# A change to a kernel

A Trainium2 kernel in raw Bass. Each change is traced through the code before it is run; then its result is given, and at the end why.

## The inputs

From the reference program:

~~~python
kernel_name = 'mk_gnn_resnorm_d4_gnn_r8_18ac4e'
~~~

The reference program's inputs, by name, type and shape:

~~~text
x: float32 [6250, 96]
src: int32 [206250]
dst: int32 [206250]
edge_attr_32: float32 [206250, 32]
L0_gnn_qW: float32 [96, 96]
L0_gnn_kW: float32 [96, 96]
L0_gnn_vW: float32 [96, 96]
L1_gnn_We: float32 [32, 96]
L1_gnn_be: float32 [96]
L1_gnn_W1: float32 [96, 96]
L1_gnn_b1: float32 [96]
L1_gnn_W2: float32 [96, 96]
L1_gnn_b2: float32 [96]
L1_gnn_gamma: float32 [96]
L1_gnn_beta: float32 [96]
L2_gnn_W1_msg: float32 [96, 96]
L2_gnn_W1_edge: float32 [32, 96]
L2_gnn_W1_root: float32 [96, 96]
L2_gnn_b1: float32 [96]
L2_gnn_W2_msg: float32 [96, 96]
L2_gnn_W2_edge: float32 [32, 96]
L2_gnn_W2_root: float32 [96, 96]
L2_gnn_b2: float32 [96]
L3_gnn_W: float32 [96, 96]
L3_gnn_att_src: float32 [96]
L3_gnn_att_dst: float32 [96]
L3_gnn_bias: float32 [96]
~~~

## The kernel

This version passes the check below. Parts that the changes do not touch are left out, as marked.

~~~python
from contextlib import ExitStack
import numpy as np
import concourse.bass as bass
from concourse import mybir
F32 = mybir.dt.float32
BF16 = mybir.dt.bfloat16
I32 = mybir.dt.int32
U16 = mybir.dt.uint16
ALU = mybir.AluOpType
ACT = mybir.ActivationFunctionType
AX_X = mybir.AxisListType.X
P = 128
K = 4
U = 4
CH = P * K
G = 7
# ... lines 17 to 30 left out
        self.sem, self.names = sem, list(names)
    def give(self, instruction, name):
        assert name in self.names
        instruction.then_inc(self.sem, 1)
    def wait(self, eng, name, it, back=0):
# ... lines 36 to 52 left out
def build(nc, t, n_nodes, n_edges, D, DE):
    NT, NCH = padded_sizes(n_nodes, n_edges)
    NG = NT // G
    NROW = NT * P
    EP = NCH * CH
    EC = EP // P
    CHS = CH // 4
    QTR = EP // 4
# ... lines 61 to 64 left out
    TROW = NROW + P
    IB, PB = 11, 7
    SC = 1 << IB
    NCH0 = -(-(n_edges + n_nodes) // (CH * U)) * U
# ... lines 69 to 74 stand in the diff
        return (k - IB - 1) % 2
    assert P * SC >= EP0 and EP0 % SC == 0 and n_nodes + P < 0x7F00 - KEY0
    HW = D + 2
# ... lines 78 to 80 left out
    assert NTL <= 4 * 512
    assert TROW % P == 0 and D % HEADS == 0 and NT <= P and CH == 512
# ... lines 83 to 92 left out
    keep_row = scratch("keep_row", (EP,), BF16)
    neg_row = scratch("neg_row", (EP,), BF16)
    ad_row = scratch("ad_row", (EP,))
    adst_lin = scratch("adst_lin", (EP, 1))
    scan_out = scratch("scan_out", (EP + 6 * CHS + 1, D))
    scan_out3 = scratch("scan_out3", (EP + 1, HW))
    def bcast_row(ap1d, parts, n):
        return ap1d.rearrange("(a n) -> a n", a=1).to_broadcast([parts, n])
    with ExitStack() as top:
# ... lines 102 to 110 left out
        def keepb(name, shape, dt=F32):
            return top.enter_context(nc.sbuf_tensor(name, shape, dt))
        X = keepb("X", [P, NT, D])
        R = keepb("R", [P, NT, D])
        ident = keepb("ident", [P, P])
        ones_f = keepb("ones_f", [1, P])
        eps_col = keepb("eps_col", [P, 1])
        part_col = keepb("part_col", [P, 1])
        node_q = keepb("node_q", [P, NT])
        end_idx = keepb("end_idx", [P, NT], I32)
        start_idx = keepb("start_idx", [P, NT], I32)
        sum_idx = keepb("sum_idx", [P, NT], I32)
        span = keepb("span", [P, 3, NT])
        shut = keepb("shut", [P, 3, NT])
        flag = keepb("flag", [P, NT])
        src_cols = keepb("src_cols", [P, NCH * K + 2 * K], I32)
        src_tcols = keepb("src_tcols", [P, NTL + U * K], I32)
        dst0_cols = keepb("dst0_cols", [P, NTL0], I32)
        top_score = keepb("top_score", [P, NTL0])
# ... lines 130 to 135 stand in the diff
        Wyi, Wrc = keepb("Wyi", [D, 2 * D]), keepb("Wrc", [D, D])
        w96 = {n: keepb("w_" + n, [D, D]) for n in
               ("qW", "kW", "vW", "W1", "W2", "W1_msg", "W1_root", "W2_msg", "W2_root", "W")}
        we = {n: keepb("we_" + n, [P, K * D]) for n in ("We", "W1_edge", "W2_edge")}
        cols = {n: keepb("c_" + n, [D, 1]) for n in ("b1", "b2", "gamma", "beta")}
        rows = {n: keepb("r_" + n, [P, D]) for n in ("be", "l2b1", "l2b2", "bias")}
        att = keepb("att", [D, 2])
# ... lines 143 to 158 left out
            def sb(self, n, shape, dt=F32):
                return self.ctx.enter_context(nc.sbuf_tensor(f"{self.name}_{n}", shape, dt))
            def ps(self, n, shape):
                return self.ctx.enter_context(nc.psum_tensor(f"{self.name}_{n}", shape, F32))
            def sem(self, n):
                if self.group and not n.startswith("g"):
                    key = f"{self.group}_{n}"
                    if key not in group_sems:
                        group_sems[key] = top.enter_context(nc.semaphore(key))
                    self.used.append(group_sems[key])
                    return group_sems[key]
                return self.ctx.enter_context(nc.semaphore(f"{self.name}_{n}"))
# ... lines 171 to 174 left out
        def dve_layernorm(e, V, it, y, d, sq, s1, s2, out, y_step, act, out_free=lambda: None):
# ... lines 176 to 199 left out
        with Phase("prep", group="prep") as ph:
# ... lines 201 to 213 left out
            zero = ph.sb("zero", [P, HW])
# ... lines 215 to 223 left out
            before = ph.sb("before", [P, NT])
# ... lines 225 to 237 left out
            s_q, s_kv, s_z = ph.sem("q"), ph.sem("kv"), ph.sem("z")
            p_io, p_set, p_ident, p_node, p_mat, p_tail = (ph.sem("p_" + n) for n in ("io", "set", "ident", "node", "mat", "tail"))
            t_tr, t_mm, t_f = ph.sem("t_tr"), ph.sem("t_mm"), ph.sem("t_f")
            a_xT, a_tab, a_ff, a_row, a_le, a_cnt = (ph.sem("a_" + n) for n in ("xT", "tab", "ff", "row", "le", "cnt"))
            s_v, s_prev, s_st = ph.sem("v"), ph.sem("prev"), ph.sem("st")
            s_ready, s_fwd, s_up, s_cross, s_back, s_low = (ph.sem(n) for n in ("ready", "fwd", "up", "cross", "back", "low"))
            s_src, s_rel, s_keep, s_int, s_last, s_turn = (ph.sem(n) for n in ("src", "rel", "keep", "int", "last", "turn"))
# ... lines 245 to 250 left out
            T0 = R0 * SC // P
# ... lines 252 to 269 left out
            with nc.Block() as block:
                @block.sync
                def _(e):
                    e.dma_start(raw[0][:, 0:W], t["sort_src"]).then_inc(s_ld, 16)
                    e.dma_start(raw[1][:, 0:W], t["sort_dst"]).then_inc(s_ld, 16)
                    with nc.allow_non_contiguous_dma(reason="one element of each row"):
# ... lines 276 to 286 left out
                    e.dma_start(q_tab[NROW:TROW, :], zero[:, 0:D]).then_inc(s_z, 16)
                    e.dma_start(scan_out[EP + 6 * CHS:EP + 6 * CHS + 1, :], zero[0:1, 0:D]).then_inc(s_z, 16)
# ... lines 289 to 301 stand in the diff
                    e.dma_start(src_lin.rearrange("(p c) -> p c", c=SC), raw[0][R0:R0 + EP0 // SC, :]).then_inc(s_st, 16)
                    e.wait_ge(s_rel, 1)
                    e.dma_start(rel_row.rearrange("(p c) -> p c", c=SC), rel_b[R0:R0 + EP0 // SC, :]).then_inc(s_st, 16)
                    e.wait_ge(s_keep, 2)
                    e.dma_start(keep0_row.rearrange("(p c) -> p c", c=SC), keep0_b[R0:R0 + EP0 // SC, :]).then_inc(s_st, 16)
                    e.wait_ge(s_st, 48)
                @block.gpsimd
                def _(e):
                    e.iota(part_i[:, :], pattern=[[0, 1]], base=0, channel_multiplier=1).then_inc(p_io, 1)
                    e.memset(ident[:, :], 0.0).then_inc(p_ident, 1)
                    e.wait_ge(p_ident, 1)
                    e.affine_select(out=ident[:, :], in_=ident[:, :], compare_op=ALU.not_equal, fill=1.0, base=0,
# ... lines 314 to 322 left out
                    e.memset(zero[:, :], 0.0).then_inc(p_set, 1)
# ... lines 324 to 337 left out
                    for q in range(NT):
# ... lines 339 to 341 left out
                        e.indirect_dma_start(got_i[:, q % G, :], None, t["dst_pad"].rearrange("(r c) -> r c", c=CH),
                                             bass.IndirectOffsetOnAxis(row_i[:, q:q + 1], axis=0)).then_inc(row_got[q % G], 16)
                    e.wait_ge(a_cnt, NT)
                    e.tensor_scalar(tmp[:, :], in_row[:, :], 0.5, CH / 2, ALU.mult, ALU.add).then_inc(p_tail, 1)
                    e.tensor_scalar(row_f[:, :], row_f[:, :], float(CH), None, ALU.mult).then_inc(p_tail, 1)
# ... lines 347 to 349 left out
                    e.tensor_scalar(row_f[:, :], upto[:, 1:NT + 1], -1.0 - EP, None, ALU.add).then_inc(p_tail, 1)
# ... lines 351 to 355 left out
                    e.tensor_scalar(tmp[:, :], flag[:, :], -2.0 * EP, 2.0 * EP, ALU.mult, ALU.add).then_inc(p_tail, 1)
# ... lines 357 to 362 left out
                    e.tensor_scalar(row_f[:, :], row_f[:, :], float(EP), None, ALU.add).then_inc(p_tail, 1)
# ... lines 364 to 479 left out
                def _(e):
                    n_done = [0]
                    def then(ins):
                        n_done[0] += 1
                        ins.then_inc(s_v, 1)
                        e.wait_ge(s_v, n_done[0])
# ... lines 486 to 493 left out
                    words = A2[0][:, :].bitcast(U16)
# ... lines 495 to 563 left out
                    assert at == sorted_in[0]
                    e.wait_ge(s_ready, 2 * PB + 2)
                    words = A2[sorted_in[0]][:, :].bitcast(U16)
                    src_f = S2[0]
                    e.tensor_scalar(src_f[:, :], words[:, 1::2], -float(KEY0), None, ALU.add).then_inc(s_src, 1)
# ... lines 569 to 573 left out
                    e.tensor_tensor(keep0_b[:, 1:SC], src_f[:, 1:SC], src_f[:, 0:SC - 1], ALU.is_equal).then_inc(s_keep, 1)
                    e.wait_ge(s_prev, 16)
                    e.tensor_tensor(keep0_b[:, 0:1], src_f[:, 0:1], prev[:, :], ALU.is_equal).then_inc(s_keep, 1)
                    e.wait_ge(s_turn, 2)
# ... lines 578 to 585 stand in the diff
            pick = [ph.sb(f"pick{i}", [P, K, P]) for i in range(4)]
            rel = [ph.sb(f"rel{i}", [P, 2 * CH], BF16) for i in range(4)]
            KR = 5
# ... lines 589 to 599 left out
            s_init = ph.sem("init")
            s_rel = [ph.sem(f"rel{i}") for i in range(4)]
            s_keep = [ph.sem(f"mask{i}") for i in range(KR)]
            s_w = [ph.sem(f"w{u}") for u in range(U)]
            s_g = edge_got
            s_st = [ph.sem(f"st{u}") for u in range(U)]
            a_pick, v_prod, v_red, v_clip, v_pay, v_scan = (ph.sem("v_" + n) for n in ("pick", "prod", "red", "clip", "pay", "scan"))
# ... lines 607 to 623 left out
            keep_b = pf.sb("keep_b", [P, EC], BF16)
            neg_b = pf.sb("neg_b", [P, EC], BF16)
            s_dst, v_keep, s_kept = pf.sem("dst"), pf.sem("keep"), pf.sem("st")
            v_half, t_first, a_first, a_le, a_row, a_cnt, v_end = (pf.sem(n) for n in ("ld", "pe", "first", "le", "row", "cnt", "f"))
# ... lines 628 to 644 left out
            with nc.Block() as block:
                @block.sync
                def _(e):
                    def store(c):
                        e.wait_ge(a_out, c + 1)
                        e.dma_start(out_c[c], out[c % U][:, :, :].rearrange("p k d -> p (k d)")).then_inc(s_st[c % U], 16)
                    BEHIND = 13
                    for c in range(NCH0):
                        u = c % U
                        after(e, t_q, c - U + 1)
                        for k in range(K):
                            row = e.value_load(first_row[0:1, c * K + k:c * K + k + 1], min_val=0, max_val=TROW - P)
                            e.dma_start(window[u][:, k, :], q_tab[bass.ds(row, P), :]).then_inc(s_w[u], 16)
# ... lines 658 to 662 left out
                        if c == 3 * BEHIND:
                            e.wait_ge(v_keep, 2)
                            e.dma_start(keep_row.rearrange("(p c) -> p c", p=P), keep_b[:, :]).then_inc(s_kept, 16)
# ... lines 666 to 669 left out
                    for u in range(U):
                        e.wait_ge(s_st[u], 16 * (NCH0 // U))
                @block.gpsimd
                def _(e):
                    for c in range(NCH0):
                        i = c % RG0
                        after(e, v_pay, c - RG0 + 1)
                        for k in range(min(K, TILES0 - c * K)):
                            e.indirect_dma_start(got[i][:, k, :], None, kv_tab,
                                                 bass.IndirectOffsetOnAxis(dst_c[:, c * K + k:c * K + k + 1], axis=0)).then_inc(s_g[i], 16)
                        if GOT_AT <= c < GOT_AT + 2 * NT and (c - GOT_AT) % 2 == 0:
# ... lines 681 to 683 left out
                            e.indirect_dma_start(found[:, q % G, :], None, src_lin.rearrange("(r c) -> r c", c=CH),
                                                 bass.IndirectOffsetOnAxis(row_i[:, q:q + 1], axis=0)).then_inc(row_got[q % G], 16)
                    clear_ended(e)
                @block.tensor
                def _(e):
# ... lines 689 to 694 left out
                    def turn_back(c):
                        e.wait_ge(v_scan, c + 1)
                        after(e, a_out, c - 1)
                        for k in range(K):
                            ins = e.transpose(B[c % 2][:, k * PAY:(k + 1) * PAY], run[c % 3][:, k::K], ident[0:PAY, 0:PAY])
                        ins.then_inc(t_back, 1)
# ... lines 701 to 722 left out
                def _(e):
                    def scan(c):
                        e.wait_ge(t_fwd, c + 1)
                        e.wait_ge(s_keep[c // 2 % KR], 16 * (c // 2 // KR + 1))
                        after(e, v_scan, c)
                        after(e, t_back, c - 2)
                        at = c % 2 * CH
                        e.tensor_tensor_scan(run[c % 3][:, :], keep[c // 2 % KR][:, at:at + CH], M[c % 3][0:PAY, :], run[(c + 2) % 3][:, CH - 1:CH],
                                             ALU.mult, ALU.add).then_inc(v_scan, 1)
                    def masks():
                        e.wait_ge(s_dst, 32)
                        e.tensor_tensor(keep_b[:, :], dst_i[:, :], prev_i[:, :], ALU.is_equal).then_inc(v_keep, 1)
                        e.wait_ge(v_keep, 1)
                        e.tensor_scalar(neg_b[:, :], keep_b[:, :], -NEG, NEG, ALU.mult, ALU.add).then_inc(v_keep, 1)
                    def ends():
                        e.wait_ge(a_cnt, NT)
                        e.tensor_scalar(in_row[:, :], in_row[:, :], 0.5, CH / 2 - 1, ALU.mult, ALU.add).then_inc(v_end, 1)
                        e.wait_ge(v_end, 1)
                        e.scalar_tensor_tensor(upto[:, :], row_f[:, :], float(CH), in_row[:, :], ALU.mult, ALU.add).then_inc(v_end, 1)
                        e.wait_ge(v_end, 2)
# ... lines 743 to 752 stand in the diff
                        if c == LAST:
                            for b in range(LAST - SL, LAST):
                                scan(b)
# ... lines 756 to 764 left out
                        e.scalar_tensor_tensor(score[s][:, :, :], raw_score(c), -10.0,
                                               top_score[:, c * K:(c + 1) * K].unsqueeze(2).to_broadcast([P, K, HEADS]),
# ... lines 767 to 780 left out
                def _(e):
                    def to_out(c):
                        e.wait_ge(t_back, c + 1)
                        if c >= U:
                            e.wait_ge(s_st[c % U], 16 * (c // U))
                        e.activation(out[c % U][:, :, :], B[c % 2][:, 0:K * PAY].rearrange("p (k d) -> p k d", k=K), ACT.Copy).then_inc(a_out, 1)
# ... lines 787 to 797 left out
                    def keep_in(j):
                        after(e, v_scan, 2 * (j - KR) + 2)
                        e.dma_start(keep[j % KR][:, :], keep_c[j:j + 1].to_broadcast([PAY, 2 * CH])).then_inc(s_keep[j % KR], 16)
# ... lines 801 to 819 left out
                    e.activation(first_f[:, :], first_row[0:1, 0:NTL0:K], ACT.Copy).then_inc(a_first, 1)
# ... lines 821 to 854 left out
        with Phase("n2", group="node") as ph:
# ... lines 856 to 862 left out
            V = ph.steps("V", ["den", "rden", "res", "y"] + LN + ["biased"])
            A = ph.steps("A", ["ln_std"])
            s_g, got_before, s_o = node_got, list(node_got_before), ph.sem("o")
            zero = ph.sb("zero", [P, EC])
            lo, hi, past = ph.sb("lo", [P, NT]), ph.sb("hi", [P, NT]), ph.sb("past", [P, 3, NT])
            rem, low_f, low_i = ph.sb("rem", [P, NT]), ph.sb("low_f", [P, NT]), ph.sb("low_i", [P, NT], I32)
            v_idx = ph.sem("own")
            s_z, s_zd = ph.sem("z"), ph.sem("zd")
            with nc.Block() as block:
                @block.sync
                def _(e):
                    e.wait_ge(s_z, 1)
                    e.dma_start(adst_lin.rearrange("(p r) d -> p (r d)", p=P), zero[:, :]).then_inc(s_zd, 16)
                    e.wait_ge(s_zd, 16)
                @block.gpsimd
                def _(e):
                    for it in range(NG):
                        V.wait(e, "res", it, 2)
                        for g in range(G):
                            e.indirect_dma_start(agg[it % 2][:, g, :], None, scan_out0,
                                                 bass.IndirectOffsetOnAxis(end0_idx[:, it * G + g:it * G + g + 1], axis=0)).then_inc(s_g[it % 2], 16)
                    clear_ended(e)
                @block.vector
                def _(e):
                    e.memset(zero[:, :], 0.0).then_inc(s_z, 1)
# ... lines 888 to 890 left out
                    for j in range(3):
                        e.tensor_scalar(past[:, j, :], hi[:, :], float(EDGES[j]), None, ALU.is_ge).then_inc(v_idx, 1)
                    e.wait_ge(v_idx, 5)
                    for j in range(3):
                        e.scalar_tensor_tensor(span[:, j, :], lo[:, :], float(EDGES[j]), past[:, j, :], ALU.is_lt, ALU.mult).then_inc(v_idx, 1)
# ... lines 896 to 941 left out
        def edge_pass(name, relu, mask_row, op0, op1, edge_w, root=None):
            with Phase(name, group="edge") as ph:
# ... lines 944 to 957 left out
                s_init = ph.sem("init")
# ... lines 959 to 961 left out
                s_st = [ph.sem(f"st{i}") for i in range(3)]
# ... lines 963 to 971 left out
                with nc.Block() as block:
                    @block.sync
                    def _(e):
# ... lines 975 to 981 left out
                        def store(s):
                            e.wait_ge(v_back, s + 1)
                            e.dma_start(out_c[s], out[s % 3][:, :, :].rearrange("p k d -> p (k d)")).then_inc(s_st[s % 3], 16)
# ... lines 985 to 1025 left out
                    def _(e):
# ... lines 1027 to 1046 left out
                        def scan(s):
                            e.wait_ge(v_fwd, s + 1)
                            e.wait_ge(s_mask[s // 2 % RM], 64 * (s // 2 // RM + 1))
                            after(e, v_scan, s)
                            after(e, v_back, s - 2)
                            at = s % 2 * W2
                            for j in range(3):
                                ins = e.tensor_tensor_scan(run[s % 3][:, j, :], mask[s // 2 % RM][:, at:at + W2], F[s % 2][:, j * W2:(j + 1) * W2],
                                                           run[(s + 2) % 3][:, j, W2 - 1:W2], op0, op1)
                            ins.then_inc(v_scan, 1)
# ... lines 1057 to 1115 left out
        with Phase("n3", group="node") as ph:
# ... lines 1117 to 1133 left out
            t_mean, v_mean = ph.sem("V"), ph.sem("H")
# ... lines 1135 to 1223 left out
            with Phase("n3b", group="prep") as p2:
# ... lines 1225 to 1230 left out
                s_st = [p2.sem(n) for n in ("q", "kv")]
                v_yT, v_spread, v_mv, v_rstd, v_shift, v_tab = (p2.sem(n) for n in ("p_io", "p_set", "p_node", "p_mat", "p_tail", "s_v"))
# ... lines 1233 to 1236 left out
                with nc.Block() as block:
# ... lines 1238 to 1267 left out
                    def _(e):
# ... lines 1269 to 1271 left out
                        def moments_of(it):
                            i = it % 2
                            after(e, a_std, it - 1)
                            for h, (lo, hi) in enumerate(HALVES):
# ... lines 1276 to 1278 left out
                                ins.then_inc(v_spread, 1)
                            for h, (lo, hi) in enumerate(HALVES):
                                e.wait_ge(v_spread, 2 * it + h + 1)
# ... lines 1282 to 1284 left out
                        def scaled(it):
# ... lines 1286 to 1292 left out
                            if it > 1:
                                e.wait_ge(s_st[i], 16 * (it // 2))
# ... lines 1295 to 1306 left out
                    def _(e):
                        for it in range(NG):
                            e.wait_ge(v_tab, 2 * it + 2)
                            e.dma_start(x_tab[cols_of(it), :].rearrange("(g p) d -> p g d", p=P), tab[it % 2][:, :, :]).then_inc(s_st[it % 2], 16)
                        for i in range(2):
                            e.wait_ge(s_st[i], 16 * len(range(i, NG, 2)))
        for i in range(2):
            node_got_before[i] += 16 * G * len(range(i, NG, 2))
        edge_pass("e2a", False, neg_row, ALU.add, ALU.max, we["W1_edge"], root=(Wrc, rows["l2b1"], rstd_all))
# ... lines 1316 to 1321 stand in the diff
            s_st = [ph.sem(n) for n in ("a_r1", "a_h2")]
            v_sum, v_conv = ph.sem("v_h"), ph.sem("v_bn")
            carried, s_carried, v_carry = ph.sb("carried", [P, 3, D]), ph.sem("carried"), ph.sem("v_carry")
            t_tr, t_mm, a_xT, a_tab = ph.sem("t_tr"), ph.sem("t_m1"), ph.sem("a_hT"), ph.sem("a_std")
            with nc.Block() as block:
# ... lines 1327 to 1331 left out
                def _(e):
                    e.wait_ge(s_carried, 16)
                    bridge_maxima(e, bridge, carried, 0, v_carry)
                    for it in range(NG):
# ... lines 1336 to 1340 left out
                        e.wait_ge(v_sum, it + 1)
                        after(e, t_tr, it - 1)
# ... lines 1343 to 1348 stand in the diff
                        i = it % 2
                        e.wait_ge(v_conv, it + 1)
                        after(e, a_xT, it - 1)
                        for g in range(G):
                            ins = e.transpose(XP[i][0:D, g * P:(g + 1) * P], conv[i][:, g, :], ident[:, :])
# ... lines 1354 to 1361 left out
                def _(e):
                    for it in range(NG):
# ... lines 1364 to 1367 left out
                        if it > 1:
                            e.wait_ge(s_st[i], 16 * (it // 2))
                        e.activation(tab[i][:, :, :], O[i][:, 0:G * P].rearrange("p (g c) -> p g c", c=P)[:, :, 0:D], ACT.Copy).then_inc(a_tab, 1)
# ... lines 1371 to 1376 stand in the diff
                    for i in range(2):
                        e.wait_ge(s_st[i], 16 * len(range(i, NG, 2)))
# ... lines 1379 to 1382 left out
        with Phase("n6", group="node") as ph:
# ... lines 1384 to 1387 left out
            WT, w_ext = ph.sb("WT", [D, D]), ph.sb("w_ext", [D + 1, HW])
# ... lines 1389 to 1392 left out
            s_st = [ph.sem(n) for n in ("o", "own")]
# ... lines 1394 to 1396 left out
            LAG = 3
            by_tile = lambda o: o[:, 0:G * P].rearrange("p (g c) -> p g c", c=P)
            with nc.Block() as block:
                @block.gpsimd
                def _(e):
                    def ends(it):
                        after(e, v_sum, it - 1)
                        for g in range(G):
                            q = it * G + g
                            e.indirect_dma_start(agg[it % 2][:, g, :], None, scan_out, bass.IndirectOffsetOnAxis(sum_idx[:, q:q + 1], axis=0)).then_inc(s_g[it % 2], 16)
                    def starts(it):
                        e.wait_ge(a_ad, it + 1)
                        for g in range(G):
                            q = it * G + g
                            e.indirect_dma_start(adst_lin, bass.IndirectOffsetOnAxis(start_idx[:, q:q + 1], axis=0), adst[:, q:q + 1],
                                                 None, bounds_check=EP - 1, oob_is_err=False).then_inc(s_sc, 16)
# ... lines 1413 to 1419 stand in the diff
                def _(e):
                    def head(it):
# ... lines 1422 to 1466 left out
                def _(e):
                    e.transpose(TP[0][0:D, 0:D], w96["W"][:, :], ident[0:D, 0:D]).then_inc(t_w, 1)
                    e.wait_ge(a_w, 1)
                    e.matmul(O[0][0:D, 0:2], WT[:, :], att[:, :], start=True, stop=True).then_inc(t_w, 1)
# ... lines 1471 to 1485 left out
                def _(e):
# ... lines 1487 to 1490 left out
                    def table(it):
# ... lines 1492 to 1497 left out
                        e.activation(adst[:, tiles_of(it)], o[:, :, D + 1], ACT.Copy).then_inc(a_ad, 1)
                        if it > 1:
                            e.wait_ge(s_st[i], 16 * (it // 2))
# ... lines 1501 to 1507 left out
                    e.activation(WT[:, :], TP[0][0:D, 0:D], ACT.Copy).then_inc(a_w, 1)
# ... lines 1509 to 1519 left out
                def _(e):
                    e.dma_start(carried[:, :, :], carried_rows.to_broadcast([P, 3, D])).then_inc(s_carried, 16)
                    for it in range(NG):
                        e.wait_ge(a_tab, it + 1)
                        e.dma_start(h_tab[cols_of(it), :].rearrange("(g p) d -> p g d", p=P), tab[it % 2][:, :, :]).then_inc(s_st[it % 2], 16)
                    for i in range(2):
                        e.wait_ge(s_st[i], 16 * len(range(i, NG, 2)))
        for i in range(2):
            node_got_before[i] += 16 * G * len(range(i, NG, 2))
        with Phase("e3", group="edge") as ph:
            NI, BT = NCH // U, U * K
            s_passed = ph.sem("passed")
# ... lines 1532 to 1539 stand in the diff
            ad_t = ph.sb("ad_t", [BT, P])
            neg_t = ph.sb("neg_t", [BT, P], BF16)
            z = ph.sb("z", [BT, P])
            zl = ph.sb("zl", [BT, P])
            own = ph.sb("own", [BT, P])
# ... lines 1545 to 1561 left out
            WT = ph.ps("WT", [P, 512])
            s_init, s_row = ph.sem("init"), ph.sem("row")
            s_keep, s_first, s_spread, v_spread, t_carry = (ph.sem(n) for n in ("mask0", "mask1", "mask2", "v_scan", "t_attr"))
            s_g, got_before = edge_got, list(edge_got_before)
            s_st = [ph.sem(f"st{u}") for u in range(U)]
            T = [ph.steps(f"T{u}", ["fwd", "back"]) for u in range(U)]
            A = [ph.steps(f"A{u}", ["msg", "out"]) for u in range(U)]
            V = [ph.steps(f"V{u}", ["top", "add", "scan"]) for u in range(U)]
            H = ph.steps("H", [f"hold{u}" for u in range(U)] + ["exp"])
            TB = ph.steps("TB", ["scores", "last", "carry", "weights"])
            VB = ph.steps("VB", ["z", "leaky", "own", "open", "carry0", "openrow", "carry", "rm0", "rm", "before", "w", "d",
                                  "high", "rest", "mid", "mid32", "low"])
            ad_b = ad_row.rearrange("(b t e) -> b t e", t=BT, e=P)
# ... lines 1575 to 1580 stand in the diff
                return not isinstance(it, int) or (it - 1) * U + u >= lag
            def lagging(u, lag):
                v, back = behind(u, lag)
                return v, back + 1
            with nc.Block() as block:
                @block.sync
                def _(e):
                    pm = lambda ap: ap.rearrange("(p c) -> p c", p=P)
# ... lines 1589 to 1595 stand in the diff
                        v, back = lagging(u, 1)
                        A[v].wait(e, "out", it, back)
                        e.dma_start(out_c[bass.ds(it * U + (u - 1 - U), 1)].rearrange("a p x -> (a p) x"),
                                    out[v][:, :, :].rearrange("p k d -> p (k d)")).then_inc(s_st[v], 16)
                    def body(it):
                        VB.wait(e, "d", it, 1)
                        e.dma_start(ad_t[:, :], ad_b[bass.ds(it, 1)].rearrange("a t e -> (a t) e")).then_inc(s_row, 16)
                        e.dma_start(neg_t[:, :], neg_b[bass.ds(it, 1)].rearrange("a t e -> (a t) e")).then_inc(s_row, 16)
                        for u in range(U):
# ... lines 1605 to 1617 stand in the diff
                        for q in range(c * K, min(c * K + K, TILES)):
                            k = q % K
                            e.indirect_dma_start(got[c % RG][:, k, :], None, h_tab, bass.IndirectOffsetOnAxis(src_tcols[:, q:q + 1], axis=0)).then_inc(s_g[c % RG], 16)
                    clear_ended(e)
                @block.tensor
                def _(e):
                    def turn_back(it, u):
                        v, back = lagging(u, 1)
                        V[v].wait(e, "scan", it, back)
                        w, back2 = lagging(u, 3)
                        A[w].wait(e, "out", it, back2)
                        for k in range(K):
                            ins = e.transpose(B[v % 2][:, k * HW:(k + 1) * HW], run[v % 2][:, k::K], ident[0:HW, 0:HW])
                        T[v].give(ins, "back")
                    def step(it, u):
# ... lines 1633 to 1636 left out
                        V[v].wait(e, "scan", it, back)
# ... lines 1638 to 1646 left out
                    def batch(it):
                        H.wait(e, f"hold{U - 1}", it)
                        TB.give(e.transpose(ST, hold[:, :, D + 1], ident[:, :]), "scores")
                        VB.wait(e, "open", it)
                        e.sem_inc(s_passed, 1)
                        e.transpose(CT[:, 0:BT], own[:, P - 1:P], ident[0:BT, 0:BT])
                        TB.give(e.transpose(CT[:, BT:2 * BT], opened[:, :], ident[0:BT, 0:BT]), "last")
                        VB.wait(e, "carry", it)
                        e.sem_inc(s_passed, 1)
                        TB.give(e.transpose(PV, carry[:, 0:BT], ident[0:1, 0:1]), "carry")
                        VB.wait(e, "rm", it)
                        e.transpose(WT[:, BT:2 * BT], rm[:, 1:P + 1], ident[0:BT, 0:BT])
                        H.wait(e, "exp", it)
                        e.sem_inc(s_passed, 1)
                        TB.give(e.transpose(WT[:, 0:BT], wd[:, 0, :], ident[0:BT, 0:BT]), "weights")
                    def body(it):
                        if not isinstance(it, int) or it > 0:
# ... lines 1664 to 1703 stand in the diff
                        x, back3 = lagging(u, 3)
                        A[v].wait(e, "msg", it, back)
                        T[v].wait(e, "fwd", it, back)
                        V[w].wait(e, "scan", it, back2)
                        T[x].wait(e, "back", it, back3)
                        p, q = v % 2, w % 2
                        V[v].give(e.tensor_tensor_scan(run[p][:, :], Z[p][0:HW, :], msg[p][:, :], run[q][:, CH - 1:CH], ALU.mult, ALU.add), "scan")
                    def step(it, u):
# ... lines 1712 to 1715 left out
                        V[u].give(e.tensor_copy(emsg[u % 2][:, :, DN], WT[:, BT + u * K:BT + (u + 1) * K]), "top")
                        V[u].give(e.tensor_tensor(emsg[u % 2][:, :, 0:DN], hold[:, u * K:(u + 1) * K, 0:DN],
                                                  WT[:, u * K:(u + 1) * K].unsqueeze(2).to_broadcast([P, K, DN]), ALU.mult), "add")
# ... lines 1719 to 1728 left out
                        VB.give(e.tensor_tensor_scan(own[:, :], neg_t[:, :], zl[:, :], NEG, ALU.add, ALU.max), "own")
# ... lines 1730 to 1737 left out
                        VB.give(e.tensor_tensor(z[:, :], rm[:, 0:P], neg_t[:, :], ALU.add), "before")
# ... lines 1739 to 1747 left out
                    def body(it):
                        for u in range(U):
                            if not isinstance(it, int) or it > 0:
# ... lines 1751 to 1759 stand in the diff
                        v, back = lagging(u, 1)
                        T[v].wait(e, "back", it, back)
                        wait_stored(e, s_st[v], it, back)
                        A[v].give(e.activation(out[v][:, :, :], B[v % 2][:, 0:K * HW].rearrange("p (k d) -> p k d", k=K), ACT.Copy), "out")
                    def step(it, u):
                        v, back = lagging(u, 2)
                        T[u].wait(e, "fwd", it, 1)
                        V[v].wait(e, "scan", it, back)
                        A[u].give(e.activation(msg[u % 2][:, :], M[u % 2][0:HW, :], ACT.Copy), "msg")
                        if summed(it, u, 1):
                            to_out(it, u)
                    def body(it):
                        for u in range(U):
# ... lines 1773 to 1775 left out
                            if c * K < TILES:
                                e.wait_ge(s_g[c % RG], landed(c))
                            V[u].wait(e, "add", it, 1)
                            H.give(e.activation(hold[:, u * K:(u + 1) * K, :], got[c % RG][:, :, :], ACT.Copy), f"hold{u}")
# ... lines 1780 to 1788 stand in the diff
            m2, mx = ph.sb("m2", [P, G]), ph.sb("mx", [P, G])
            ex = [ph.sb(f"ex{i}", [P, 2, G]) for i in range(2)]
            den, part = ph.sb("den", [P, G]), ph.sb("part", [P, 2, G])
            own = [ph.sb(f"own{i}", [P, G, D]) for i in range(2)]
# ... lines 1793 to 1798 left out
            s_own = ph.sem("own")
            F = ph.steps("V", ["edge_max", "or_none", "top", "edge_z", "own_z"])
# ... lines 1801 to 1806 left out
            with nc.Block() as block:
                @block.gpsimd
                def _(e):
                    for it in range(NG):
                        S.wait(e, "edges", it, 2)
                        for g in range(G):
                            e.indirect_dma_start(agg[it % 2][:, g, :], None, scan_out3,
                                                 bass.IndirectOffsetOnAxis(end_idx[:, it * G + g:it * G + g + 1], axis=0)).then_inc(s_g[it % 2], 16)
                    clear_ended(e)
                @block.vector
                def _(e):
# ... lines 1818 to 1829 left out
                    def shares(it):
# ... lines 1831 to 1838 left out
                        A.wait(e, "own", it, 1)
                        S.wait(e, "edges", it, 1)
                        W.give(e.tensor_tensor(part[:, :, :], w[:, :, :], den[:, :].unsqueeze(1).to_broadcast([P, 2, G]), ALU.mult), "share")
                    def sums(it):
# ... lines 1843 to 1847 left out
                        A.wait(e, "own", it)
# ... lines 1849 to 1869 left out
                    e.tensor_tensor(z2[:, :], asrc[:, :], adst[:, :], ALU.add).then_inc(s_own, 1)
# ... lines 1871 to 1890 left out
                def _(e):
                    def store(it):
                        O.wait(e, "out", it)
                        e.dma_start(t["out"][it * (G * P):(it + 1) * (G * P), :].rearrange("(g p) d -> p g d", p=P), X[:, it * G:(it + 1) * G, :]).then_inc(s_o, 16)
# ... lines 1895 to 1927 left out
def kernel(**inputs):
# ... lines 1929 to 1931 left out
    n_nodes, D = x.shape
    n_edges, DE = attr.shape
    NT, NCH = padded_sizes(n_nodes, n_edges)
# ... lines 1935 to 1965 left out
~~~

## The check

Each version is built for the chip and then run in the instruction-level simulator with its race detector on. The run must end, and the outputs must be finite and agree with the reference within bounds. A version can fail by a data race, a semaphore race, a deadlock, NaN or inf, wrong values, a read of memory that it has not written, or a refusal by the build. The simulator fills memory that was never written with NaN and refuses most reads of bytes that still belong to an earlier tile.

## Change 1, to the kernel above

~~~diff
--- before.py
+++ after.py
@@ -69,6 +69,7 @@
     NTL0 = NCH0 * K
     EP0 = NCH0 * CH
     KEY0 = 0x3000
+    FILLED3 = -(-n_edges // CH) * CH
     sorted_in = [(IB * (IB + 1) // 2) % 2]
     first_out = (sorted_in[0] + IB - 1) % 2
     def cross_in(k):
@@ -130,6 +131,7 @@
         first_row = keepb("first_row", [1, NTL0], I32)
         end0_idx = keepb("end0_idx", [P, NT], I32)
         asrc = keepb("asrc", [P, NT])
+        still = keepb("still", [P, EC])
         adst = keepb("adst", [P, NT])
         rstd_all = keepb("rstd_all", [P, NT])
         mean_m = keepb("mean_m", [D, D])
@@ -289,13 +291,15 @@
                     for j in range(6):
                         e.dma_start(scan_out[EP + j * CHS:EP + (j + 1) * CHS, :], zero[:, 0:D]).then_inc(s_z, 16)
                     e.dma_start(scan_out3[EP:EP + 1, :], zero[0:1, :]).then_inc(s_z, 16)
+                    for r in range(FILLED3, EP, P):
+                        e.dma_start(scan_out3[r:r + P, :], zero[:, :]).then_inc(s_z, 16)
                     e.wait_ge(p_set, 1 + len(we))
                     for dst, src in loads:
                         e.dma_start(dst, src).then_inc(s_w, 16)
                     e.wait_ge(s_w, 16 * len(loads))
                     e.wait_ge(s_q, 16 * NG)
                     e.wait_ge(s_kv, 16 * NG)
-                    e.wait_ge(s_z, 144)
+                    e.wait_ge(s_z, 144 + 16 * ((EP - FILLED3) // P))
                     e.wait_ge(s_src, 1)
                     e.dma_start(prev[1:P, 0:1], S2[0][0:P - 1, SC - 1:SC]).then_inc(s_prev, 16)
                     e.wait_ge(s_int, 1)
@@ -578,8 +582,6 @@
                     words = S2[1][:, :].bitcast(U16)
                     e.tensor_copy(dst0_cols[:, :], words[:, 2 * T0:2 * (T0 + NTL0):2])
                     e.tensor_scalar(first_row[:, :], words[0:1, 2 * T0 + 1:2 * (T0 + NTL0):2], -float(KEY0), None, ALU.add)
-                    then(e.tensor_scalar(top_score[:, :], words[:, 2 * T0:2 * (T0 + NTL0):2], float(n_nodes), 10010.0, ALU.is_lt, ALU.mult))
-                    then(e.tensor_scalar(top_score[:, :], top_score[:, :], -10000.0, None, ALU.add))
         with Phase("e0", group="edge") as ph, Phase("find0", group="node") as pf:
             QL, SL, RG0 = 3, 3, RG
             dst_c = dst0_cols
@@ -743,10 +745,13 @@
                         e.tensor_scalar(end0_idx[:, :], upto[:, :], 0.0, None, ALU.max).then_inc(v_end, 1)
                         e.wait_ge(v_end, 3)
                     e.memset(run[2][:, :], 0.0).then_inc(s_init, 1)
+                    e.tensor_scalar(top_score[:, :], dst0_cols[:, :], float(n_nodes), 10010.0, ALU.is_lt, ALU.mult).then_inc(s_init, 1)
                     e.memset(half_col[:, :], NCH0 / 2 - 1).then_inc(v_half, 1)
                     e.memset(one_col[:, :], 1.0).then_inc(v_half, 1)
-                    e.wait_ge(s_init, 1)
+                    e.wait_ge(s_init, 2)
                     e.tensor_scalar(minus_p[:, :], part_col[:, :], -1.0, None, ALU.mult).then_inc(v_half, 1)
+                    e.tensor_scalar(top_score[:, :], top_score[:, :], -10000.0, None, ALU.add).then_inc(s_init, 1)
+                    e.wait_ge(s_init, 3)
                     LAST = NCH0 - 1
                     for c in range(NCH0):
                         s = c % 2
@@ -1316,6 +1321,8 @@
         with Phase("n4", group="node") as ph:
             agg, both, conv, tab = ([ph.sb(f"{n}{i}", [P, G, D]) for i in range(2)] for n in ("agg", "both", "conv", "tab"))
             bridge = ph.sb("bridge", [P, G, D])
+            keep_b, zeros = ph.sb("keep_b", [P, EC], BF16), ph.sb("zeros", [P, EC])
+            s_keep, v_still = ph.sem("own"), ph.sem("V")
             XP = [ph.ps(f"XP{i}", [P, 1024]) for i in range(2)]
             O = [ph.ps(f"O{i}", [P, 1024]) for i in range(2)]
             s_g, got_before = node_got, list(node_got_before)
@@ -1343,6 +1350,11 @@
                         e.scalar_tensor_tensor(conv[i][:, :, :], both[i][:, :, :], 0.01, both[i][:, :, :], ALU.mult, ALU.max).then_inc(v_conv, 1)
                         if it + 1 < NG:
                             bridge_maxima(e, bridge, carried, it + 1, v_carry)
+                    e.memset(zeros[:, :], 0.0).then_inc(v_still, 1)
+                    e.wait_ge(s_keep, 16)
+                    e.wait_ge(v_still, 1)
+                    e.tensor_tensor_scan(still[:, :], keep_b[:, :], zeros[:, :], 1.0, ALU.mult, ALU.add).then_inc(v_still, 1)
+                    e.wait_ge(v_still, 2)
                 @block.tensor
                 def _(e):
                     for it in range(NG):
@@ -1371,6 +1383,7 @@
                 @block.sync
                 def _(e):
                     e.dma_start(carried[:, :, :], carried_rows.to_broadcast([P, 3, D])).then_inc(s_carried, 16)
+                    e.dma_start(keep_b[:, :], keep_row.rearrange("(p c) -> p c", p=P)).then_inc(s_keep, 16)
                     for it in range(NG):
                         e.wait_ge(a_tab, it + 1)
                         e.dma_start(x_tab[cols_of(it), :].rearrange("(g p) d -> p g d", p=P), tab[it % 2][:, :, :]).then_inc(s_st[it % 2], 16)
@@ -1413,7 +1426,7 @@
                     for it in range(NG + LAG):
                         if it < NG:
                             ends(it)
-                        if it >= LAG:
+                        if LAG <= it < NG + LAG - 1:
                             starts(it - LAG)
                     clear_ended(e)
                 @block.vector
@@ -1532,8 +1545,6 @@
             first = ph.sb("first", [P, EC])
             keep_b = ph.sb("keep_b", [P, EC], BF16)
             ad_e = ph.sb("ad_e", [P, EC])
-            still = ph.sb("still", [P, EC])
-            zeros = ph.sb("zeros", [P, EC])
             row = ph.sb("row", [1, P])
             got = [ph.sb(f"got{u}", [P, K, HW]) for u in range(RG)]
             hold = ph.sb("hold", [P, BT, HW])
@@ -1575,6 +1586,9 @@
             neg_b = neg_row.rearrange("(b t e) -> b t e", t=BT, e=P)
             out_c = scan_out3[0:EP, :].rearrange("(c p k) d -> c p (k d)", p=P, k=K)
             TILES = -(-n_edges // P)
+            LEFT = -(-TILES // K) - (NI - 1) * U
+            assert 0 < LEFT <= U
+            BEYOND = (NI, LEFT) if LEFT < U else (NI + 1, 0)
             def landed(c):
                 return got_before[c % RG] + 16 * sum(max(0, min(K, TILES - a * K)) for a in range(c % RG, c + 1, RG))
             def summed(it, u, lag):
@@ -1589,7 +1603,7 @@
                     e.dma_start(keep_b[:, :], pm(keep_row)).then_inc(s_keep, 16)
                     e.wait_ge(starts_put, 16 * G * NG)
                     e.dma_start(first[:, :], adst_lin.rearrange("(p c) d -> p (c d)", p=P)).then_inc(s_first, 16)
-                    e.wait_ge(v_spread, 5)
+                    e.wait_ge(v_spread, 4)
                     e.dma_start(pm(ad_row), ad_e[:, :]).then_inc(s_spread, 16)
                     e.wait_ge(s_spread, 16)
                     def store(it, u):
@@ -1605,13 +1619,16 @@
                             if summed(it, u, 1):
                                 store(it, u)
                     loop(e, NI, body, apart=4)
+                    for u in range(LEFT):
+                        store(NI, u)
+                    store(*BEYOND)
                     for u in range(U):
-                        store(NI, u)
-                    store(NI + 1, 0)
-                    for u in range(U):
-                        e.wait_ge(s_st[u], 16 * NI)
+                        e.wait_ge(s_st[u], 16 * (NI if u < LEFT else NI - 1))
                 @block.gpsimd
                 def _(e):
+                    for q in range((NG - 1) * G, NT):
+                        e.indirect_dma_start(adst_lin, bass.IndirectOffsetOnAxis(start_idx[:, q:q + 1], axis=0), adst[:, q:q + 1],
+                                             None, bounds_check=EP - 1, oob_is_err=False).then_inc(starts_put, 16)
                     for c in range(NCH):
                         if c >= RG:
                             H.wait(e, f"hold{(c - RG) % U}", (c - RG) // U)
@@ -1664,40 +1681,38 @@
                             for u in range(U):
                                 step(it, u)
                         batch(it)
-                    e.wait_ge(v_spread, 2)
+                    e.wait_ge(v_spread, 1)
                     e.transpose(small[0:1, 0:P], still[:, EC - 1:EC], ident[:, :])
                     e.transpose(small[0:1, P:2 * P], ad_e[:, EC - 1:EC], ident[:, :]).then_inc(t_carry, 1)
+                    e.wait_ge(v_spread, 3)
+                    e.transpose(WT[:, 0:1], row[:, :], ident[0:1, 0:1]).then_inc(t_carry, 1)
                     e.wait_ge(v_spread, 4)
-                    e.transpose(WT[:, 0:1], row[:, :], ident[0:1, 0:1]).then_inc(t_carry, 1)
-                    e.wait_ge(v_spread, 5)
-                    e.wait_ge(s_init, 9)
+                    e.wait_ge(s_init, 8)
                     loop(e, NI, body, apart=4)
-                    for u in range(U):
+                    for u in range(LEFT):
                         step(NI, u)
-                    turn_back(NI + 1, 0)
+                    turn_back(*BEYOND)
                 @block.vector
                 def _(e):
                     e.memset(run[1][:, :], 0.0).then_inc(s_init, 1)
                     e.memset(carry[:, :], 0.0).then_inc(s_init, 1)
                     e.memset(sel[:, :, :], 0.0).then_inc(s_init, 1)
                     e.memset(parts[:, :], 0.0).then_inc(s_init, 1)
-                    e.memset(zeros[:, :], 0.0).then_inc(s_init, 1)
                     e.memset(row[:, :], 0.0).then_inc(s_init, 1)
-                    e.wait_ge(s_init, 6)
+                    e.wait_ge(s_init, 5)
                     for at in (0, 32, 64):
                         e.tensor_copy(sel[at:at + BT, :, 0:DN], ident[at:at + BT, at:at + BT].unsqueeze(2).to_broadcast([BT, BT, DN])).then_inc(s_init, 1)
                     e.wait_ge(s_keep, 16)
-                    e.tensor_tensor_scan(still[:, :], keep_b[:, :], zeros[:, :], 1.0, ALU.mult, ALU.add).then_inc(v_spread, 1)
                     e.wait_ge(s_first, 16)
                     e.tensor_tensor_scan(ad_e[:, :], keep_b[:, :], first[:, :], 0.0, ALU.mult, ALU.add).then_inc(v_spread, 1)
                     e.wait_ge(t_carry, 1)
                     e.tensor_copy(row[:, 1:P], small[0:1, P:2 * P - 1]).then_inc(v_spread, 1)
-                    e.wait_ge(v_spread, 3)
+                    e.wait_ge(v_spread, 2)
                     e.tensor_tensor_scan(row[:, 1:P], small[0:1, 0:P - 1], row[:, 1:P], 0.0, ALU.mult, ALU.add).then_inc(v_spread, 1)
                     e.wait_ge(t_carry, 2)
                     e.scalar_tensor_tensor(ad_e[:, :], still[:, :], WT[:, 0:1], ad_e[:, :], ALU.mult, ALU.add).then_inc(v_spread, 1)
-                    e.wait_ge(v_spread, 5)
-                    e.wait_ge(s_init, 9)
+                    e.wait_ge(v_spread, 4)
+                    e.wait_ge(s_init, 8)
                     def scan(it, u):
                         v, back = lagging(u, 1)
                         w, back2 = lagging(u, 2)
@@ -1751,9 +1766,9 @@
                                 step(it, u)
                         batch(it)
                     loop(e, NI, body, apart=4)
-                    for u in range(U):
+                    for u in range(LEFT):
                         step(NI, u)
-                    scan(NI + 1, 0)
+                    scan(*BEYOND)
                 @block.scalar
                 def _(e):
                     def to_out(it, u):
@@ -1780,9 +1795,9 @@
                         VB.wait(e, "d", it)
                         H.give(e.activation(wd[:, :, :], wd[:, :, :], ACT.Exp), "exp")
                     loop(e, NI, body, apart=4)
-                    for u in range(U):
+                    for u in range(LEFT):
                         step(NI, u)
-                    to_out(NI + 1, 0)
+                    to_out(*BEYOND)
         with Phase("n7", group="node") as ph:
             agg = [ph.sb(f"agg{i}", [P, G, HW]) for i in range(2)]
             z2, no_edge = ph.sb("z2", [P, NT]), ph.sb("no_edge", [P, NT])
~~~

### Trace

1. The diff, hunk by hunk.
   - `FILLED3 = -(-n_edges // CH) * CH`: a row bound, a multiple of 512.
   - `still` becomes a lasting [P, EC] fp32 SBUF tensor.
   - prep sync: zero rows `FILLED3..EP` of `scan_out3`, and a larger `s_z` wait.
   - prep vector: two `then(...)` writes of `top_score` go.
   - e0 vector: `top_score` is built from `dst0_cols`, with `s_init` counts 2 and 3.
   - n4 allocations: `keep_b`, `zeros`, `s_keep = ph.sem("own")`, `v_still = ph.sem("V")`.
   - n4 vector: memset and scan into `still`. n4 sync: a load of `keep_row`.
   - n6 gpsimd: the last `starts` group is not issued.
   - e3 allocations: local `still` and `zeros` go; `LEFT` and `BEYOND` are added.
   - e3 sync: `v_spread` 4, shorter tail stores, new `s_st` totals.
   - e3 gpsimd: the last scatter group, on `starts_put`.
   - e3 tensor, vector, scalar: counts shifted, tails cut to `LEFT` plus `BEYOND`.

2. Prefill. `FILLED3` and `EP = NCH * CH` are both multiples of 512, so steps of P=128 end exactly at EP. `scan_out3` has EP+1 rows, so nothing runs out of bounds. `zero` is [P, HW], as wide as the rows. The old count is 1 + 1 + 6 + 1 = 9 DMAs = 144. Each extra trip adds 16, and there are `(EP - FILLED3) // P` trips. The wait is for the total, so it also orders these writes before later phases.

3. Removed `top_score` writes. What goes with them? `then` carries `e.wait_ge(s_v, n_done[0])`, the only printed completion waits after the bare `tensor_copy(dst0_cols...)` and `tensor_scalar(first_row...)`. Both outputs are read early in e0: `dst_c` by the gpsimd gathers, `first_row` by `value_load`. Between them lies only the end of `nc.Block()`. If that boundary merely joined sequencers, this would be a race, since the Trainium skill's PSUM page says a sequencer instruction does not wait for engine completion, while a drain does. The Block's closing code is not printed. No printed line shows the race to be certain; this remains an open risk. A hidden waiter on the final `s_v` value also cannot be excluded, though none is visible.

4. `top_score` in e0. `dst0_cols` holds the same words as int32, and node numbers are far below 2^24, so `is_lt` gives the same result. Counts: `run[2]` memset 1, first write 2, `wait_ge(s_init, 2)`, second write 3, `wait_ge(s_init, 3)`. The same-engine read after write is covered twice. The reader `raw_score(c)` with `top_score[...]` is on the same vector queue, behind the last wait. Any waiter on `s_init` at 1 is still met by the memset.

5. `still` in n4. Who writes `keep_row`? e0 sync stores it after `v_keep` 2, long before. The load increments `s_keep` to 16; vector waits for 16 and for `v_still` 1 (zeros), scans with initial 1.0, then waits for 2. Operands and initial value match the removed e3 scan. Does "own" or "V" collide in n4? Its printed semaphores are a_r1, a_h2, v_h, v_bn, carried, v_carry, t_tr, t_m1, a_hT, a_std: neither appears. "own" served n2 and "V" served n2 and n3; the e2a edge pass lies between n3 and n4. The body of `clear_ended` is left out, but the names are registered through `self.used`, as every reused node name is.

6. Space. `still` now adds 4·EC bytes in each phase before e3, and n4 also takes 6·EC. e3 itself loses 4·EC for `zeros`. With EC at most about 2048 this could be 8 KiB lasting. The sizes of the left-out buffers are not shown, so no total can be formed.

7. Scatter split. n6 trips: `it` from 3 to NG+1, groups 0..NG-2. e3 adds `q` from `(NG-1)*G` to NT-1, G transfers. Total 16·G·NG, if `s_sc` and `starts_put` are one semaphore; their binding is left out, but e3 already waited on `starts_put` for transfers issued as `s_sc`. The removed `e.wait_ge(a_ad, it + 1)` guarded the last `adst` group. ACT writes that group and afterwards gives the last `a_tab`, for which n6 sync waits at trip NG-1; ACT is strict FIFO, then comes the phase end. `adst` lasts across phases. Zeroing of `adst_lin` finished at n2's `wait_ge(s_zd, 16)`. The sync load of `first` waits for the total, so it sees every scatter. The new DMAs wait on nothing, hence no cycle with sync.

8. e3 counts. `s_init`: five memsets (run, carry, sel, parts, row), wait 5, three copies, 8. `v_spread`: `ad_e` 1; tensor waits 1 and gives `t_carry` 1; row copy 2; wait 2; row scan 3; tensor waits 3 and gives `t_carry` 2; final `ad_e` 4; sync, tensor and vector wait 4. Tensor reads `still` without a wait, but n4's `wait_ge(v_still, 2)` closed it phases earlier. The former wait at 2 needed both scans; now 1 means exactly `ad_e`.

9. Tail. `TILES` in chunks is C = ceil(n_edges/512), and `LEFT = C - (NI-1)*4`. Take LEFT=2: `store(NI,0)` writes chunk (NI-1)·4-1, `store(NI,1)` chunk (NI-1)·4, `store(NI,2)` chunk (NI-1)·4+1 = C-1. The first unwritten row is C·512 = `FILLED3`. With LEFT=4, `BEYOND=(NI+1,0)` gives chunk NI·4-1, the old ending.

10. Are tail waits still met? With LEFT=2, vector `scan(NI,2)` concerns v=1: `msg` and `fwd` of v=1 came from `step(NI,1)` on scalar and tensor, and the preceding scan came in vector's `step(NI,1)`. Tensor `turn_back(NI,2)` waits for that scan, scalar `to_out(NI,2)` for that back, store for that out: a chain without a cycle. Stores per slot: 0 and 1 have NI, 2 and 3 have NI-1, as the wait says. The earlier `batch(NI-1)` still runs in full. Middle trips are untouched.

11. Do skipped rows matter in n7? Real edge ends lie below n_edges, and nodes without edges go to row EP, zeroed before. The skipped chunks hold padding only, and are finite zeros.

12. Weighing. Counts, tails, fill rows and scatter totals agree. No fault is certain on every schedule. The riskiest new access is e0's read of `dst0_cols` and `first_row` after step 3's lost waits. The visible line separating it from its writer is the end of prep's `with nc.Block() as block:`, whose drain is not printed. Next comes the lasting `still` in space. The forecast is a pass, with a race second.

Verdict before the run: it passes the check (chance of passing: 70 in 100).

### Result

The version passed the check.

## Why change 1 passed

A near version produced NaN or inf:

~~~text
NonfiniteError: scan_out3 has 98 nan elements, 0.78125% of the runs that the gather moves
~~~

From that version to this one:

~~~diff
--- before.py
+++ after.py
@@ -70,4 +70,5 @@
     EP0 = NCH0 * CH
     KEY0 = 0x3000
+    FILLED3 = -(-n_edges // CH) * CH
     sorted_in = [(IB * (IB + 1) // 2) % 2]
     first_out = (sorted_in[0] + IB - 1) % 2
@@ -291,4 +292,6 @@
                         e.dma_start(scan_out[EP + j * CHS:EP + (j + 1) * CHS, :], zero[:, 0:D]).then_inc(s_z, 16)
                     e.dma_start(scan_out3[EP:EP + 1, :], zero[0:1, :]).then_inc(s_z, 16)
+                    for r in range(FILLED3, EP, P):
+                        e.dma_start(scan_out3[r:r + P, :], zero[:, :]).then_inc(s_z, 16)
                     e.wait_ge(p_set, 1 + len(we))
                     for dst, src in loads:
@@ -297,5 +300,5 @@
                     e.wait_ge(s_q, 16 * NG)
                     e.wait_ge(s_kv, 16 * NG)
-                    e.wait_ge(s_z, 144)
+                    e.wait_ge(s_z, 144 + 16 * ((EP - FILLED3) // P))
                     e.wait_ge(s_src, 1)
                     e.dma_start(prev[1:P, 0:1], S2[0][0:P - 1, SC - 1:SC]).then_inc(s_prev, 16)
~~~

The cut tails in e3 issue only `LEFT` + 1 stores, the last of them for chunk C-1, where C is `n_edges` divided by 512, rounded up. The rows of `scan_out3` from `FILLED3` = 512·C to EP are therefore no longer written in e3, but the n7 gather through `end_idx` can still name one.

The near version lacks the zero fill and fails there: 98 NaN elements are 0.78125%, or 1/128, of the moved runs. One of the 128 gathered rows was unwritten, which makes a row 98 wide (`HW = D + 2`). Row EP is zeroed in both versions, so the bad index lay in the skipped rows. It is likely the end of a run of padding edges, whose index code is not printed.

Here `for r in range(FILLED3, EP, P)` writes zeros to exactly those rows. Both bounds are multiples of 512, so 128-row steps end at EP. `s_z` is awaited at `144 + 16 * ((EP - FILLED3) // P)`, which is the 9 old DMAs plus every new one, so all have landed before prep ends. The e3 stores stay below `FILLED3` and never meet the fill.

The deciding rule comes from the message and the check: a gather must not move never-written rows, even if their values might go unused. The DMA page supplies the rule that only the full semaphore count means the data landed.

On a chip. No chip run of this version is shown, and a pass in the simulator leaves that open.

The trace in hindsight. The forecast was right. Steps 2 and 9 decided it: the fill covers all rows that the shortened tail skips, and the wait counts every fill DMA. Step 11 reached "finite zeros" but excused the skipped rows with "Real edge ends lie below n_edges, and nodes without edges go to row EP". As an account of all gathered rows this is false: the near run gathered 1 row of 128 outside both sets. That step rested on left-out index code and so missed that the fill is essential. The other recounted numbers stand. The pass settles step 3's doubt about the removed waits in the simulator, and, since the version was built, step 6's doubt about space. Step 7's binding of `s_sc` to `starts_put` rests on left-out lines; the pass is consistent with it.

To carry over. When a change stops storing padding rows of a scratch tensor, check every later gather index, padding entries included, for rows that are now unwritten. If any remain reachable, check that a fill covers exactly that range and that its completion wait counts every fill DMA.
